# A change to a kernel

A Trainium2 kernel in raw Bass. Each change is traced through the code before it is run; then its result is given, and at the end why.

## The inputs

From the reference program:

~~~python
kernel_name = 'mk_conv_attn_hybrid_d2_conv_nhwc256_r4_ff904c'
~~~

The reference program's inputs, by name, type and shape:

~~~text
x: float32 [2, 16, 16, 64]
L0_conv_in_proj_w: float32 [64, 256]
L0_conv_conv_w: float32 [128, 128, 3, 3]
L0_conv_conv_b: float32 [128]
L0_conv_xproj_w: float32 [192, 128]
L0_conv_dt_w: float32 [4, 128, 16]
L0_conv_dt_b: float32 [4, 128]
L0_conv_A_logs: float32 [4, 128, 16]
L0_conv_Ds: float32 [4, 128]
L0_conv_out_proj_w: float32 [128, 64]
L1_attn_Wq: float32 [64, 64]
L1_attn_bq: float32 [64]
L1_attn_Wk: float32 [64, 64]
L1_attn_bk: float32 [64]
L1_attn_Wv: float32 [64, 64]
L1_attn_bv: float32 [64]
L1_ffn_router_w: float32 [8, 64]
L1_ffn_w1: float32 [8, 682, 64]
L1_ffn_w2: float32 [8, 64, 682]
L1_ffn_w3: float32 [8, 682, 64]
~~~

## The kernel

This version passes the check below. Parts that the changes do not touch are left out, as marked.

~~~python
import concourse.bass as bass
from concourse import mybir
from contextlib import ExitStack
FP32 = mybir.dt.float32
BF16 = mybir.dt.bfloat16
ALU = mybir.AluOpType
ACT = mybir.ActivationFunctionType
AX = mybir.AxisListType
B, H, W, C = 2, 16, 16, 64
L = H * W
T = B * L
P = 128
NT = T // P
D = 2 * C
N = 16
R = 16
K = 4
G = 32
E = 8
HID = 682
BODY = 4
LAG = 4
PAIRS = E // 2
STEPS = -(-2 * HID // P)
SHARED = HID // P
CUT = HID - SHARED * P
GROUPS = SHARED + 1
ORDER = [t for j in range(SHARED) for t in (j, SHARED + 1 + j)] + [SHARED]
TAPS = 9
WARM_UP = 8
GATED = 4 * BODY
QK_AT = 3 * N
DELTA_AT = [10, N + 11, 2 * N + 10]
TIMES_AT = [12, N + 13, 2 * N + 12]
REACH = 3
WIN = P + 4
NEG = -1.0e30
def hybrid_kernel(nc, x_grp, x_chan, x_tok, in_proj, conv_w, conv_b, xproj, dt_wb, a_logs, d_skip,
                  out_proj, w_qkv, w_router, w_up, w_down, out):
    ctx = ExitStack()
    with ctx:
        def sb(name, shape, dt=FP32):
            return ctx.enter_context(nc.sbuf_tensor(name, shape, dt))
        def sem(name):
            return ctx.enter_context(nc.semaphore(name))
        ps = ctx.enter_context(nc.psum_tensor("ps", [P, 8, 512], FP32))
# ... lines 47 to 52 left out
        w_xp = sb("w_xp", [D, K // 2, 2 * R + 4 * N])
        w_rep = sb("w_rep", [D, K, 3 * 2 * N])
# ... lines 55 to 69 left out
        sel_row = sb("sel_row", [3 * 2 * N, 2 * N], BF16)
# ... lines 71 to 78 left out
        xpad = sb("xpad", [D, B, H + 2, W + 2])
        zs = sb("zs", [D, T])
        u = sb("u", [D, K, T])
        d_cross = sb("d_cross", [D, K // 2, D])
        bc = sb("bc", [3 * 2 * N, 2, T], BF16)
        minus = sb("minus", [3 * 2 * N, 2 * 3 * 2 * N], BF16)
        left = sb("left", [3 * 2 * N, T])
        mid = sb("mid", [3 * 2 * N, T], BF16)
        delta = sb("delta", [D, K, T])
        du = sb("du", [D, 2, T])
        rings = sb("rings", [D, 4, BODY * T])
        da = rings[:, 0].rearrange("p (q b l) -> p q b l", q=BODY, b=B)
        hs, cs, hc = (rings[:, r].rearrange("p (q t) -> p q t", q=BODY) for r in (1, 2, 3))
        gated = rings[:].rearrange("p r (q t) -> p (r q) t", q=BODY)
        yg = sb("yg", [D, T])
        t1 = sb("t1", [P, NT, C])
        t2 = sb("t2", [P, NT, C])
        st = sb("st", [P, NT, 6])
        mv = sb("mv", [P, NT, 2])
# ... lines 98 to 125 left out
        gate = sb("gate", [P, NT, E])
        si = sb("si", [P, 2, T])
        ysb = sb("ysb", [P, T])
        gy = sb("gy", [P, NT, 2, C])
        acc = sb("acc", [P, NT, 2, C])
        res = sb("res", [P, NT, C])
# ... lines 132 to 136 left out
        stored = sem("stored")
        pool_step = sem("pool_step")
        dve_step = sem("dve_step")
        warm_set = sem("warm_set")
        dt_zero = sem("dt_zero")
        shared_zero = sem("shared_zero")
        pad_zero = sem("pad_zero")
        xp_in, dt_in = sem("xp_in"), sem("dt_in")
        xpT_ready, xpT_kept, comb_ready, comb_kept = (
            sem(n) for n in ("xpT_ready", "xpT_kept", "comb_ready", "comb_kept"))
        left_ready, mid_ready = sem("left_ready"), sem("mid_ready")
        da_zero = sem("da_zero")
        sd_ready, mr_ready, mrc_ready, mrc_copied, xn_ready = (
            sem(n) for n in ("sd_ready", "mr_ready", "mrc_ready", "mrc_copied", "xn_ready"))
        flip_ready = sem("flip_ready")
        xi_ready, xi_padded, conv_ready, u_ready, turned_ready, z_done = (
            sem(n) for n in ("xi_ready", "xi_padded", "conv_ready", "u_ready", "turned_ready", "z_done"))
        proj_ready, rest_ready, part_kept = (
            sem(n) for n in ("proj_ready", "rest_ready", "part_kept"))
        aexp_ready, aneg_ready, diag_ready = (sem(n) for n in ("aexp_ready", "aneg_ready", "diag_ready"))
        dt_ready, delta_ready, du_ready = (sem(n) for n in ("dt_ready", "delta_ready", "du_ready"))
        b_ready, b_used, c_ready, c_kept, da_ready, scanned, weighted, summed = (
            sem(n) for n in ("b_ready", "b_used", "c_ready", "c_kept", "da_ready", "scanned",
                             "weighted", "summed"))
# ... lines 161 to 166 left out
            sem(n) for n in ("qk_ready", "v_ready", "qk_kept_d", "qk_kept_a", "v_ones", "v_kept", "s_ready",
                             "mx_ready", "pr_ready"))
        prT_ready, prT_kept_a, prT_kept_d, o_ready, fd_kept_d, fd_kept_a = (
            sem(n) for n in ("prT_ready", "prT_kept_a", "prT_kept_d", "o_ready", "fd_kept_d", "fd_kept_a"))
        fT_ready, lo_ready, lsub_ready, le_ready = (
            sem(n) for n in ("fT_ready", "lo_ready", "lsub_ready", "le_ready"))
        y_half, y_turned, half_ready = (sem(n) for n in ("y_half", "y_turned", "half_ready"))
        acc_set = sem("acc_set")
        up_ready, silu_ready, glu_ready, down_done, y_kept, yT_ready, y_added = (
            sem(n) for n in ("up_ready", "silu_ready", "glu_ready", "down_done", "y_kept", "yT_ready",
                             "y_added"))
        def tile_rows(s):
            return min(P, 2 * HID - ORDER[s] * P)
        def groups_through(S):
            return GROUPS * (S // STEPS) + S % STEPS // 2 + 1
        block = ctx.enter_context(nc.Block())
        def driven(q):
            return ps[:, BANKS_IN[q], :]
        def wait(eng, s, value):
            if isinstance(value, int) and value <= 0:
                return
            eng.wait_ge(s, value)
        def states_loop(body):
            for k in range(K):
                for i in range(N // BODY):
                    body(k, i)
        BANK_B, BANK_XP, BANK_C, BANK_Y = 0, 2, 4, 6
        BANK_DT = 7
        BANKS_IN = (0, 1, 3, 7)
        BANK_XPT, BANK_COMB = 3, 4
        BANK_WARM = 4
        PRM_IN = 16 * 4
        BANK_H, BANK_O = 0, 6
        @block.sync
        def _(sp):
            sp.dma_start(xg[:], x_grp).then_inc(x_in, 16)
            sp.dma_start(xc[:], x_chan).then_inc(xc_in, 16)
            sp.dma_start(w_in[:], in_proj).then_inc(win_in, 16)
            sp.dma_start(w_xp[:], xproj).then_inc(xp_in, 16)
            sp.dma_start(w_conv[:], conv_w).then_inc(conv_in, 16)
            sp.dma_start(b_conv[:], conv_b).then_inc(prm_in, 16)
            sp.dma_start(a_log[:], a_logs).then_inc(prm_in, 16)
            sp.dma_start(dsk[:], d_skip).then_inc(prm_in, 16)
            sp.dma_start(b_dt[:], dt_wb[R].rearrange("k d -> d k"), allow_slow_non_contiguous=True).then_inc(prm_in, 16)
            sp.dma_start(xt[:], x_tok).then_inc(xt_in, 16)
            sp.dma_start(w_out[:], out_proj).then_inc(out_in, 16)
            sp.dma_start(wqkv[:], w_qkv).then_inc(qkv_in, 16)
            sp.dma_start(w_rt[:], w_router).then_inc(qkv_in, 16)
            def load_up(pair):
                for which in range(2):
                    sp.dma_start(wup[which * C:(which + 1) * C, pair], w_up[:, pair, which]).then_inc(up_in[pair], 16)
            def load_down(pair):
                first, second, to = w_down[2 * pair], w_down[2 * pair + 1], wdn[:, pair]
                own = P - CUT
                full = (HID - own) // P
                last = HID - own - full * P
                for dst, src in (
                        (to[:, 0:SHARED, :], first[0:SHARED * P].rearrange("(j p) c -> p j c", p=P)),
                        (to[0:CUT, SHARED, :], first[SHARED * P:HID]),
                        (to[CUT:P, SHARED + 1, :], second[0:own]),
                        (to[:, SHARED + 2:SHARED + 2 + full, :],
                         second[own:own + full * P].rearrange("(j p) c -> p j c", p=P)),
                        (to[0:last, SHARED + 2 + full, :], second[own + full * P:HID])):
                    sp.dma_start(dst, src).then_inc(down_in[pair], 16)
            sp.wait_ge(shared_zero, 1)
            for pair in range(PAIRS):
                load_up(pair)
                load_down(pair)
            for b in range(B):
                sp.wait_ge(half_ready, b + 1)
                sp.dma_start(out[:, 2 * b:2 * b + 2, :], res[:, 2 * b:2 * b + 2, :]).then_inc(stored, 16)
            sp.wait_ge(stored, 16 * B)
        @block.gpsimd
        def _(pool):
            done = [0]
            def step(ins):
                done[0] += 1
                ins.then_inc(pool_step, 1)
            def wait_steps():
                pool.wait_ge(pool_step, done[0])
            step(nc.gpsimd.memset(sel_grp[:], 0.0))
            step(nc.gpsimd.memset(ident[:], 0.0))
# ... lines 249 to 266 left out
            step(nc.gpsimd.affine_select(out=minus[:], in_=minus[:], compare_op=ALU.is_ge, fill=0.0,
                                         base=-2 * N, pattern=[[-2 * N, 2], [0, 6 * N]], channel_multiplier=1))
            pool.wait_ge(xp_in, 16)
            for k in range(K):
                half, odd = k // 2, k % 2
# ... lines 272 to 284 left out
            def times_u(k):
                pool.wait_ge(delta_ready, k + 1)
                if k == 2:
                    pool.wait_ge(turned_ready, 1)
                else:
                    pool.wait_ge(u_ready, (1, 2, 0, 3)[k])
                nc.gpsimd.tensor_tensor(du[:, k % 2, :], delta[:, k, :], u[:, k, :], ALU.mult).then_inc(du_ready, 1)
            def body(k, i):
                for q in range(BODY):
                    n = k * N + BODY * i + q
                    wait(pool, scanned, n + 1)
                    if q % 2 == 0:
                        wait(pool, c_kept, k * N // 2 + BODY // 2 * i + q // 2 + 1)
                    wait(pool, summed, n - BODY + 1)
                    nc.gpsimd.tensor_tensor(hc[:, q], hs[:, q], cs[:, q], ALU.mult).then_inc(weighted, 1)
                    if n in TIMES_AT:
                        times_u(k + 1)
            def by_columns(ap, inner):
                return ap.rearrange(f"p (b {inner}) -> p b w h", b=B, h=H, w=W)
            pool.wait_ge(u_ready, 1)
            nc.gpsimd.tensor_copy(by_columns(u[:, 2, :], "w h"), by_columns(u[:, 0, :], "h w")).then_inc(turned_ready, 1)
            times_u(0)
            states_loop(body)
        @block.scalar
        def _(act):
            nc.scalar.preload_act_table_set("sqrt_and_others")
            act.wait_ge(dt_zero, 1)
            for odd in range(2):
                act.dma_start(w_dt[odd * R:(odd + 1) * R].rearrange("r (h o) d -> r h o d", o=2)[:, :, odd],
                              dt_wb[0:R].rearrange("r (h o) d -> r h o d", o=2)[:, :, odd]).then_inc(dt_in, 16)
            act.wait_ge(dve_step, 3)
            nc.scalar.activation(sd_g[:], mr_g[:, 1:2], ACT.Sqrt).then_inc(sd_ready, 1)
            act.wait_ge(xpT_ready, K // 2)
            nc.scalar.activation(w_xpT[:].rearrange("r h c -> r (h c)"), ps[0:2 * R, BANK_XPT, 0:K // 2 * D], ACT.Copy).then_inc(xpT_kept, 1)
            nc.scalar.preload_act_table_set("silu_and_others")
            act.wait_ge(xi_ready, 1)
# ... lines 321 to 325 left out
            act.wait_ge(xi_ready, 2)
            nc.scalar.activation(zs[:], ps[:, 1, :], ACT.Silu).then_inc(z_done, 1)
            nc.scalar.preload_act_table_set("exp_and_others")
            act.wait_ge(prm_in, PRM_IN)
# ... lines 330 to 332 left out
            nc.scalar.activation(u[:, 0, :], ps[:, 2, :], ACT.Silu, bias=b_conv[:]).then_inc(u_ready, 1)
            def keep_part(k, part):
                if part == 0:
                    act.wait_ge(proj_ready, k + 1)
                else:
                    act.wait_ge(rest_ready, 2 * (k - 1) + part)
                nc.scalar.activation(bc[:, k % 2, :], ps[0:6 * N, BANK_XP, :], ACT.Copy).then_inc(part_kept, 1)
            def softplus(k):
                act.wait_ge(dt_ready, k + 1)
                nc.scalar.activation(delta[:, k, :], ps[:, BANK_XP if k else BANK_DT, :], ACT.Softplus, bias=b_dt[:, k:k + 1]).then_inc(delta_ready, 1)
            def keep_flipped(k):
                act.wait_ge(flip_ready, (k + 1) // 2)
                nc.scalar.activation(u[:, k, :], ps[:, BANK_XP, :], ACT.Copy).then_inc(u_ready, 1)
            nc.scalar.preload_act_table_set("softplus")
            softplus(0)
            nc.scalar.preload_act_table_set("exp_and_others")
            def body(k, i):
                if i == 0:
                    act.wait_ge(delta_ready, k + 1)
                for q in range(BODY):
                    n = k * N + BODY * i + q
                    wait(act, scanned, n - BODY + 1)
                    col = BODY * i + q
                    nc.scalar.activation(da[:, q, :, 1:L],
                                         delta[:, k, :].rearrange("p (b l) -> p b l", b=B)[:, :, 1:L], ACT.Exp,
                                         scale=a_neg[:, k * N + col:k * N + col + 1]).then_inc(da_ready, 1)
                    if q % 2:
                        g = k * N // 2 + BODY // 2 * i + q // 2
                        two = slice(q - 1, q + 1)
                        act.wait_ge(c_ready, g + 1)
                        wait(act, weighted, k * N + BODY * i + q - BODY + 1)
                        nc.scalar.activation(cs[:, two], ps[:, BANK_C:BANK_C + 2, :], ACT.Copy).then_inc(c_kept, 1)
                    if n in (1, N + 3):
                        keep_flipped(2 * k + 1)
                    elif n in (4, 6, 8):
                        keep_part(1, (n - 4) // 2)
                    elif n in (N + 5, N + 7, N + 9):
                        keep_part(2, (n - N - 5) // 2)
                    elif n in (2 * N + 4, 2 * N + 6, 2 * N + 8):
                        keep_part(3, (n - 2 * N - 4) // 2)
                    if n in DELTA_AT:
                        nc.scalar.preload_act_table_set("softplus")
                        softplus(k + 1)
                        nc.scalar.preload_act_table_set("exp_and_others")
                    if n == QK_AT + 1:
                        act.wait_ge(wqkT_ready, 2)
                        nc.scalar.activation(wqkT[:].rearrange("d j c -> d (j c)"), ps[0:C, BANK_XP, 0:2 * (C + 1)],
                                             ACT.Copy).then_inc(wqkT_kept, 1)
                    elif n == QK_AT + 3:
                        act.wait_ge(wqk_ready, 1)
                        nc.scalar.activation(w_qk[:], ps[0:C + 1, BANK_XP, 2 * P:2 * P + C + 1], ACT.Copy,
                                             scale=C ** -0.5).then_inc(wqk_kept, 1)
# ... lines 385 to 391 left out
            act.wait_ge(tnT_ready, 2)
            nc.scalar.activation(tnT[0:C, L:T], ps[0:C, 3, 0:L], ACT.Copy).then_inc(tnT_kept_a, 1)
            act.wait_ge(qk_ready, 2)
            nc.scalar.activation(qk[:, L:T], ps[0:C + 1, 2, 0:L], ACT.Copy).then_inc(qk_kept_a, 1)
            for t in range(NT):
                act.wait_ge(mx_ready, t // 2 + 1)
# ... lines 398 to 400 left out
            act.wait_ge(prT_ready, NT)
            nc.scalar.activation(prT[:, NT - 1], ps[:, NT - 1, 0:2 * P], ACT.Copy).then_inc(prT_kept_a, 1)
            nc.scalar.preload_act_table_set("sqrt_and_others")
            act.wait_ge(var_ready, 2 * NT)
            nc.scalar.activation(sd[:], mv[:, :, 1], ACT.Sqrt, bias=eps[:]).then_inc(sdt_ready, 1)
            nc.scalar.preload_act_table_set("silu_and_others")
            act.wait_ge(fT_ready, 2)
            nc.scalar.activation(fd[:, L:T], ps[:, 7, 0:L], ACT.Copy).then_inc(fd_kept_a, 1)
            def keep_pair(pair):
                act.wait_ge(down_done, GROUPS * (pair + 1))
                wait(act, yT_ready, pair)
                nc.scalar.activation(ysb[:], ps[:, BANK_O + pair % 2, :], ACT.Copy).then_inc(y_kept, 1)
            for pair in range(PAIRS):
                for s in range(STEPS):
                    S = STEPS * pair + s
                    rows = tile_rows(s)
                    act.wait_ge(up_ready, S + 1)
                    wait(act, glu_ready, S - 1)
                    nc.scalar.activation(si[0:rows, S % 2, :], ps[0:rows, BANK_H + 2 * (S % 3), :],
                                         ACT.Silu).then_inc(silu_ready, 1)
                    if S == 7:
                        nc.scalar.preload_act_table_set("exp_and_others")
                        act.wait_ge(lsub_ready, 1)
                        nc.scalar.activation(le[:], lo[:], ACT.Exp).then_inc(le_ready, 1)
                        nc.scalar.preload_act_table_set("silu_and_others")
                    if pair and s == 4:
                        keep_pair(pair - 1)
            act.wait_ge(down_done, GROUPS * PAIRS)
            act.wait_ge(yT_ready, PAIRS - 1)
            for b in range(B):
                nc.scalar.activation(ysb[:, b * L:(b + 1) * L], ps[:, BANK_O + (PAIRS - 1) % 2, b * L:(b + 1) * L],
                                     ACT.Copy).then_inc(y_half, 1)
        @block.vector
        def _(dve):
            done = [0]
            def chain(ins):
                done[0] += 1
                ins.then_inc(dve_step, 1)
                dve.wait_ge(dve_step, done[0])
            nc.vector.memset(warm[:], 0.0).then_inc(warm_set, 1)
            nc.vector.memset(w_dt[:], 0.0).then_inc(dt_zero, 1)
# ... lines 442 to 462 left out
            dve.wait_ge(prm_in, PRM_IN)
            dve.wait_ge(pool_step, 8)
            for half in range(K // 2):
                chain(nc.vector.tensor_scalar(d_cross[:, half, :], ident[:], dsk[:, 2 * half:2 * half + 1], None, ALU.mult))
                nc.vector.scalar_tensor_tensor(d_cross[:, half, :], flip[:], dsk[:, 2 * half + 1:2 * half + 2],
                                               d_cross[:, half, :], ALU.mult, ALU.add).then_inc(diag_ready, 1)
            def step(ins):
                done[0] += 1
                ins.then_inc(dve_step, 1)
                return done[0]
            def body(k, i):
                if i == 0:
                    dve.wait_ge(du_ready, k + 1)
                def times_b(q):
                    n = k * N + BODY * i + q
                    dve.wait_ge(b_ready, n + 1)
                    nc.vector.tensor_tensor(driven(q), driven(q), du[:, k % 2, :], ALU.mult).then_inc(b_used, 1)
                def scan(q):
                    n = k * N + BODY * i + q
                    dve.wait_ge(da_ready, n + 1)
                    dve.wait_ge(b_used, n + 1)
                    wait(dve, weighted, n - BODY + 1)
                    nc.vector.tensor_tensor_scan(hs[:, q, :], da[:, q].rearrange("p b l -> p (b l)"),
                                                 driven(q), 0.0, ALU.mult, ALU.add).then_inc(scanned, 1)
                times_b(0)
                for q in range(1, BODY):
                    times_b(q)
                    scan(q - 1)
                scan(BODY - 1)
            dve.wait_ge(aexp_ready, 1)
            nc.vector.tensor_scalar(a_neg[:], a_exp[:], -1.0, None, ALU.mult).then_inc(aneg_ready, 1)
            dve.wait_ge(proj_ready, 1)
            nc.vector.tensor_copy(bc[:, 0, :], ps[0:6 * N, BANK_B, :]).then_inc(part_kept, 1)
            dve.wait_ge(part_kept, 1)
            nc.vector.tensor_tensor(left[:], ps[0:6 * N, BANK_B, :], bc[:, 0, :], ALU.subtract).then_inc(left_ready, 1)
            dve.wait_ge(left_ready, 1)
            nc.vector.tensor_copy(mid[4 * N:6 * N], left[4 * N:6 * N]).then_inc(mid_ready, 1)
            nc.vector.tensor_copy(bc[2 * N:4 * N, 0, :], left[2 * N:4 * N]).then_inc(part_kept, 1)
            dve.wait_ge(mid_ready, 1)
            nc.vector.tensor_tensor(bc[4 * N:6 * N, 0, :], left[4 * N:6 * N], mid[4 * N:6 * N], ALU.subtract).then_inc(part_kept, 1)
            states_loop(body)
            dve.wait_ge(y_ready, 1)
            dve.wait_ge(z_done, 1)
            for b in range(B):
                one = slice(b * L, (b + 1) * L)
                nc.vector.tensor_tensor(yg[:, one], ps[:, BANK_Y, one], zs[:, one], ALU.mult).then_inc(yg_ready, 1)
            dve.wait_ge(xt_in, 16)
            def over(ap, n):
                return ap.unsqueeze(2).broadcast_to([P, ap.shape[1], n])
            def statistics(src, t):
                return step(nc.vector.bn_stats(st[:, t, :], src[:, t, :]))
            def layer_norm(src, turn, last):
                dve.wait_ge(dve_step, last)
                for t in range(NT):
                    aggregated = nc.vector.bn_aggr(mv[:, t, :], st[:, t, :])
# ... lines 518 to 543 left out
            for b in range(B):
                dve.wait_ge(s_ready, b + 1)
                nc.vector.tensor_reduce(nm[:, 2 * b:2 * b + 2], ps[:, 5 + b, 0:2 * WIN].rearrange("p (t l) -> p t l", t=2),
                                        AX.X, ALU.max, negate=True).then_inc(mx_ready, 1)
            dve.wait_ge(v_ready, 1)
            dve.wait_ge(v_ones, 1)
# ... lines 550 to 553 left out
            for b in range(B):
# ... lines 555 to 558 left out
                for t in (2 * b, 2 * b + 1):
                    normed = step(nc.vector.scalar_tensor_tensor(t2[:, t], o_b[:, t % 2, 0:C], rsum[:, t:t + 1], t1[:, t],
                                                                 ALU.mult, ALU.add))
                dve.wait_ge(dve_step, normed)
                for t in (2 * b, 2 * b + 1):
                    last = statistics(t2, t)
            layer_norm(t2, 2, last)
            dve.wait_ge(fT_ready, 1)
            nc.vector.tensor_copy(fd[:, 0:L], ps[:, 6, 0:L]).then_inc(fd_kept_d, 1)
            nc.vector.tensor_copy(acc[:, :, 0, :], t2[:]).then_inc(acc_set, 1)
            nc.vector.memset(acc[:, :, 1, :], 0.0).then_inc(acc_set, 1)
            def router_max():
                lps = ps[:, 7, 0:NT * E].rearrange("p (t e) -> p t e", t=NT)
                dve.wait_ge(lo_ready, NT)
                chain(nc.vector.tensor_reduce(g1[:], lps, AX.X, ALU.max))
                nc.vector.tensor_tensor(lo[:], lps, over(g1[:], E), ALU.subtract).then_inc(lsub_ready, 1)
            ranks = rank[:].unsqueeze(1).broadcast_to([P, NT, E])
            def softmax():
                dve.wait_ge(le_ready, 1)
                chain(nc.vector.tensor_reduce(g2[:], le[:], AX.X, ALU.add))
                chain(nc.vector.reciprocal(g3[:], g2[:]))
                chain(nc.vector.tensor_tensor(pb[:], le[:], over(g3[:], E), ALU.mult))
            def gate_step(S):
                if S == 8:
                    softmax()
                elif S == 9:
                    chain(nc.vector.tensor_reduce(m1[:], pb[:], AX.X, ALU.max))
                    chain(nc.vector.tensor_tensor(key[:], pb[:], over(m1[:], E), ALU.is_equal))
                elif S == 10:
                    chain(nc.vector.tensor_tensor(key[:], key[:], ranks, ALU.mult))
                    chain(nc.vector.tensor_reduce(g1[:], key[:], AX.X, ALU.max))
                elif S == 11:
                    chain(nc.vector.tensor_tensor(oh1[:], key[:], over(g1[:], E), ALU.is_equal))
                    chain(nc.vector.scalar_tensor_tensor(pb2[:], oh1[:], -4.0, pb[:], ALU.mult, ALU.add))
                elif S == 12:
                    chain(nc.vector.tensor_reduce(m2[:], pb2[:], AX.X, ALU.max))
                    chain(nc.vector.tensor_tensor(key[:], pb2[:], over(m2[:], E), ALU.is_equal))
                elif S == 13:
                    chain(nc.vector.tensor_tensor(key[:], key[:], ranks, ALU.mult))
                    chain(nc.vector.tensor_reduce(g1[:], key[:], AX.X, ALU.max))
                elif S == 14:
                    chain(nc.vector.tensor_tensor(oh2[:], key[:], over(g1[:], E), ALU.is_equal))
                    chain(nc.vector.tensor_tensor(oh1[:], oh1[:], oh2[:], ALU.add))
                elif S == 15:
                    chain(nc.vector.tensor_tensor(g2[:], m1[:], m2[:], ALU.add))
                    chain(nc.vector.tensor_scalar(g2[:], g2[:], 1e-9, None, ALU.add))
                elif S == 16:
                    chain(nc.vector.reciprocal(g3[:], g2[:]))
                    chain(nc.vector.tensor_tensor(pb[:], pb[:], over(g3[:], E), ALU.mult))
                elif S == 17:
                    chain(nc.vector.tensor_tensor(gate[:], oh1[:], pb[:], ALU.mult))
            def add_pair(pair):
                dve.wait_ge(yT_ready, pair + 1)
                g_ap = gate[:, :, 2 * pair:2 * pair + 2].unsqueeze(3).broadcast_to([P, NT, 2, C])
                nc.vector.tensor_tensor(gy[:], ps[:, BANK_O + pair % 2, :].rearrange("p (t e c) -> p t e c", t=NT, e=2),
                                        g_ap, ALU.mult).then_inc(y_added, 1)
                dve.wait_ge(y_added, 2 * pair + 1)
                nc.vector.tensor_tensor(acc[:], acc[:], gy[:], ALU.add).then_inc(y_added, 1)
                dve.wait_ge(y_added, 2 * pair + 2)
            dve.wait_ge(acc_set, 2)
            for pair in range(PAIRS):
                for s in range(STEPS):
                    S = STEPS * pair + s
# ... lines 622 to 624 left out
                        dve.wait_ge(down_done, groups_through(S - GATED))
                    nc.vector.tensor_tensor(gated[0:rows, S % GATED, :], ps[0:rows, BANK_H + 2 * (S % 3) + 1, :],
                                            si[0:rows, S % 2, :], ALU.mult).then_inc(glu_ready, 1)
                    if S == 2:
                        router_max()
                    gate_step(S)
                    if pair and s == 8:
                        add_pair(pair - 1)
                    if S == STEPS * PAIRS - 2:
                        chain(nc.vector.tensor_tensor(t1[:], acc[:, :, 0, :], acc[:, :, 1, :], ALU.add))
            for t in range(NT):
                dve.wait_ge(y_turned, t + 1)
                for e in range(2):
                    at = 2 * (PAIRS - 1) + e
                    one = nc.vector.scalar_tensor_tensor((t2, res)[e][:, t], ps[:, t, e * C:(e + 1) * C],
                                                         gate[:, t, at:at + 1], (t1, t2)[e][:, t], ALU.mult, ALU.add)
                    if e == 0:
                        chain(one)
                    elif t % 2:
                        one.then_inc(half_ready, 1)
        @block.tensor
        def _(pe):
            def keep_warm(count, bank=BANK_WARM):
                for _ in range(count):
                    nc.tensor.matmul(ps[:, bank, :], warm[:, 0:P], warm[:], start=True, stop=True)
            pe.wait_ge(warm_set, 1)
            keep_warm(WARM_UP)
            pe.wait_ge(xp_in, 16)
            pe.wait_ge(pool_step, 7)
            for half in range(K // 2):
                nc.tensor.transpose(ps[0:2 * R, BANK_XPT, half * D:(half + 1) * D], w_xp[:, half, 0:2 * R], ident[:]).then_inc(xpT_ready, 1)
            pe.wait_ge(mr_ready, 1)
            for b in range(B):
                last = nc.tensor.matmul(ps[0:C, 7, 2 * b:2 * b + 2], sel_grp[:, b].rearrange("p g c -> p (g c)"),
                                        mr_g[:], start=True, stop=True)
            last.then_inc(mrc_ready, 1)
            pe.wait_ge(dt_in, 32)
            pe.wait_ge(xpT_kept, 1)
            for half in range(K // 2):
                nc.tensor.matmul(ps[:, BANK_COMB, 2 * half * D:2 * (half + 1) * D], w_xpT[:, half, :],
                                 w_dt[:, 2 * half:2 * half + 2, :].rearrange("r k d -> r (k d)"), start=True,
                                 stop=True).then_inc(comb_ready, 1)
            pe.wait_ge(xn_ready, B)
            pe.wait_ge(win_in, 16)
            for half in range(2):
                nc.tensor.matmul(ps[:, half, :], w_in[:, half * D:(half + 1) * D], xn[:], start=True,
                                 stop=True).then_inc(xi_ready, 1)
            pe.wait_ge(xi_padded, B)
            pe.wait_ge(conv_in, 16)
            for tap in range(TAPS):
                last = nc.tensor.matmul(ps[:, 2, :], w_conv[:, tap, :],
                                        xpad[:, :, tap // 3:tap // 3 + H, tap % 3:tap % 3 + W],
                                        start=(tap == 0), stop=(tap == TAPS - 1))
            last.then_inc(conv_ready, 1)
            def project(k):
                nc.tensor.matmul(ps[0:6 * N, BANK_XP if k else BANK_B, :], w_rep[:, k, :], u[:, 2 * (k // 2), :], start=True,
                                 stop=True).then_inc(proj_ready, 1)
            def take_off(k, part):
                pe.wait_ge(part_kept, 3 * k + part)
                nc.tensor.matmul(ps[0:6 * N, BANK_XP if k else BANK_B, :], minus[:, 6 * N * (part - 1):6 * N * part],
                                 bc[:, k % 2, :], start=False, stop=True, skip_group_check=True).then_inc(rest_ready, 1)
            def dt_product(k):
                nc.tensor.matmul(ps[:, BANK_XP if k else BANK_DT, :], w_comb[:, k, :], u[:, 2 * (k // 2), :], start=True,
                                 stop=True).then_inc(dt_ready, 1)
            def skip(half):
                nc.tensor.matmul(ps[:, BANK_Y, :], d_cross[:, half, :], u[:, 2 * half, :], start=(half == 0), stop=False)
            def sum_state(q, n):
                wait(pe, weighted, n + 1)
                last_state = n == K * N - 1
                nc.tensor.matmul(ps[:, BANK_Y, :], ident[:], hc[:, q % BODY, :], start=False,
                                 stop=last_state).then_inc(y_ready if last_state else summed, 1)
            def body(k, i):
                if i == 0:
                    pe.wait_ge(part_kept, 3 * (k + 1))
                for q in range(BODY):
                    n = k * N + BODY * i + q
                    if n == 3:
                        pe.wait_ge(delta_ready, 1)
                    wait(pe, scanned, n - BODY + 1)
                    nc.tensor.matmul(driven(q),
                                     sel_row[:, BODY * i + q:BODY * i + q + 1].broadcast_to([6 * N, D]),
                                     bc[:, k % 2, :], start=True, stop=True).then_inc(b_ready, 1)
                    if q % 2 == 0:
                        wait(pe, c_kept, k * N // 2 + BODY // 2 * i + q // 2)
                        for p in (q, q + 1):
                            last = nc.tensor.matmul(ps[:, BANK_C + p % 2, :],
                                                    sel_row[:, N + BODY * i + p:N + BODY * i + p + 1].broadcast_to([6 * N, D]),
                                                    bc[:, k % 2, :], start=True, stop=True)
                        last.then_inc(c_ready, 1)
                    if n >= LAG:
                        sum_state(q - LAG, n - LAG)
                    if n == 2:
                        pe.wait_ge(turned_ready, 1)
                        skip(1)
                    elif n == 3:
                        pe.wait_ge(u_ready, 2)
                        project(1)
                    elif n in (5, 7):
                        take_off(1, (n - 3) // 2)
                    elif n == N + 1:
                        pe.wait_ge(delta_ready, 2)
                        flip_channels(1)
                    elif n == N + 4:
                        pe.wait_ge(u_ready, 3)
                        project(2)
                    elif n in (N + 6, N + 8):
                        take_off(2, (n - N - 4) // 2)
                    elif n == 2 * N + 2:
                        pe.wait_ge(delta_ready, 3)
                        project(3)
                    elif n in (2 * N + 5, 2 * N + 7):
                        take_off(3, (n - 2 * N - 3) // 2)
                    elif n + 1 in DELTA_AT:
                        pe.wait_ge(part_kept, 3 * (k + 2))
                        dt_product(k + 1)
                    elif n == QK_AT:
                        transpose_qk()
                    elif n == QK_AT + 2:
                        merge_qk()
            def transpose_qk():
                pe.wait_ge(delta_ready, K)
                pe.wait_ge(qkv_in, 32)
                for j in range(2):
                    nc.tensor.transpose(ps[0:C, BANK_XP, j * (C + 1):(j + 1) * (C + 1)], wqkv[:, j, :],
                                        ident[0:C + 1, 0:C + 1]).then_inc(wqkT_ready, 1)
            def merge_qk():
                pe.wait_ge(wqkT_kept, 1)
                nc.tensor.matmul(ps[0:C + 1, BANK_XP, 2 * P:2 * P + C + 1], wqkT[:, 0, :], wqkT[:, 1, :], start=True,
                                 stop=True).then_inc(wqk_ready, 1)
            def flip_channels(half):
                nc.tensor.matmul(ps[:, BANK_XP, :], flip[:], u[:, 2 * half, :], start=True, stop=True).then_inc(flip_ready, 1)
            pe.wait_ge(u_ready, 1)
            pe.wait_ge(pool_step, 13 + 6 * K)
            project(0)
            pe.wait_ge(comb_kept, 1)
            pe.wait_ge(mrc_copied, 1)
            dt_product(0)
            flip_channels(0)
            pe.wait_ge(z_done, 1)
            pe.wait_ge(diag_ready, K // 2)
            skip(0)
            states_loop(body)
            for n in range(K * N - LAG, K * N):
                sum_state(n, n)
            keep_warm(3)
            pe.wait_ge(out_in, 16)
            for b in range(B):
# ... lines 772 to 788 left out
            for b in range(B):
                if b == 0:
                    pe.wait_ge(tnT_kept, 2)
                else:
                    pe.wait_ge(tnT_kept_a, 1)
                nc.tensor.matmul(ps[0:C + 1, 2 * b, 0:L], w_qk[:], tnT[:, b * L:(b + 1) * L], start=True, stop=True).then_inc(qk_ready, 1)
            for b in range(B):
                if b == 0:
# ... lines 797 to 830 left out
            def router():
                for t in range(NT):
                    nc.tensor.matmul(ps[:, 7, t * E:(t + 1) * E], fd[0:C, t * P:(t + 1) * P], w_rt[:], start=True,
                                     stop=True).then_inc(lo_ready, 1)
            def ups(pair, s):
                S = STEPS * pair + s
                rows, at = tile_rows(s), ORDER[s] * P
                wait(pe, glu_ready, S - 2)
                for which in range(2):
                    weights = wup[which * C:(which + 1) * C, pair].rearrange("p e h -> p (e h)")
                    last = nc.tensor.matmul(ps[0:rows, BANK_H + 2 * (S % 3) + which, :], weights[:, at:at + rows],
                                            fd[which * C:(which + 1) * C, :], start=True, stop=True)
                last.then_inc(up_ready, 1)
            def downs(pair, j):
                pe.wait_ge(glu_ready, STEPS * pair + min(2 * j + 2, STEPS))
                if j == 0:
                    pe.wait_ge(down_in[pair], 16 * 5)
                    wait(pe, y_added, 2 * (pair - 2) + 1)
                    pe.wait_ge(lsub_ready, 1)
                for e in range(2):
                    s = min(2 * j + e, STEPS - 1)
                    rows = tile_rows(s)
                    tile = SHARED + e if s == STEPS - 1 else ORDER[s] + e
                    last = nc.tensor.matmul(ps[e * C:(e + 1) * C, BANK_O + pair % 2, :], wdn[0:rows, pair, tile, :],
                                            gated[0:rows, (STEPS * pair + s) % GATED, :], start=(j == 0), stop=(j == GROUPS - 1))
                last.then_inc(down_done, 1)
            def turn_pair(pair):
                pe.wait_ge(y_kept, pair + 1)
                for t in range(NT):
                    last = nc.tensor.transpose(ps[:, BANK_O + pair % 2, t * P:(t + 1) * P], ysb[:, t * P:(t + 1) * P],
                                               ident[:])
                last.then_inc(yT_ready, 1)
# ... lines 863 to 875 left out
                            turn_pair(pair - 1)
                        for j in range(GROUPS // 2):
                            downs(pair, j)
            for j in range(GROUPS // 2, GROUPS):
                downs(PAIRS - 1, j)
            for t in range(NT):
                pe.wait_ge(y_half, t // 2 + 1)
                nc.tensor.transpose(ps[:, t, 0:P], ysb[:, t * P:(t + 1) * P], ident[:]).then_inc(y_turned, 1)
def kernel(**inputs):
    import numpy as _np
    import concourse.bacc as _bacc
    from concourse import mybir as _mybir
    from concourse.bass_utils import run_bass_kernel_spmd as _run
    i = {n: _np.asarray(a) for n, a in inputs.items()}
    x = i["x"]
    tok = x.reshape(T, C)
    cw = i["L0_conv_conv_w"]
    laid = {
        "x_grp": x.reshape(B, L, G, 2).transpose(0, 2, 3, 1).reshape(B * G, 2 * L),
        "x_chan": tok.T,
        "x_tok": tok.reshape(NT, P, C).transpose(1, 0, 2),
        "in_proj": i["L0_conv_in_proj_w"],
        "conv_w": cw.transpose(1, 2, 3, 0).reshape(D, TAPS, D),
        "conv_b": i["L0_conv_conv_b"].reshape(D, 1),
        "xproj": i["L0_conv_xproj_w"].T.reshape(D, K // 2, 2 * R + 4 * N),
        "dt_wb": _np.concatenate([i["L0_conv_dt_w"].transpose(2, 0, 1), i["L0_conv_dt_b"][None]], axis=0),
        "a_logs": i["L0_conv_A_logs"].transpose(1, 0, 2).reshape(D, K * N),
        "d_skip": _np.stack([d[::-1] if k % 2 else d for k, d in enumerate(i["L0_conv_Ds"])], axis=1),
        "out_proj": i["L0_conv_out_proj_w"],
        "w_qkv": _np.stack([_np.concatenate([i[f"L1_attn_W{n}"].T, i[f"L1_attn_b{n}"][None]], axis=0) for n in "qkv"], axis=1),
        "w_router": i["L1_ffn_router_w"].T,
        "w_up": _np.stack([i[f"L1_ffn_{n}"].reshape(PAIRS, 2, HID, C).transpose(3, 0, 1, 2) for n in ("w1", "w3")], axis=2),
        "w_down": i["L1_ffn_w2"].transpose(0, 2, 1),
    }
    nc = _bacc.Bacc("TRN2", target_bir_lowering=False, num_devices=1)
    arrays, args = {}, []
    for name, a in laid.items():
        a = _np.ascontiguousarray(a)
        arrays[f"{name}_dram"] = a
        args.append(nc.dram_tensor(f"{name}_dram", a.shape, _mybir.dt.from_np(a.dtype), kind="ExternalInput").ap())
    args.append(nc.dram_tensor("out_dram", (P, NT, C), _mybir.dt.float32, kind="ExternalOutput").ap())
    hybrid_kernel(nc, *args)
    r = _run(nc, [arrays], core_ids=[0])
    return _np.asarray(r.results[0]["out_dram"]).transpose(1, 0, 2).reshape(B, H, W, C)
~~~

## The check

Each version is built for the chip and then run in the instruction-level simulator with its race detector on. The run must end, and the outputs must be finite and agree with the reference within bounds. A version can fail by a data race, a semaphore race, a deadlock, NaN or inf, wrong values, a read of memory that it has not written, or a refusal by the build. The simulator fills memory that was never written with NaN and refuses most reads of bytes that still belong to an earlier tile. The race detector takes semaphore waits and drains, with what follows from them, as order. Queue order serves between TensorE's matmuls and transposes, except in the row-tile case below; on another engine it does not order a compute instruction's write after an earlier compute instruction's read, whatever the distance. It also counts as data races, when nothing orders them, two engines on one PSUM bank and 32-partition quadrant, reads included; two matmuls from different row tiles of one tiling mode into one bank and quadrant; and two Pool instructions in which different Q7 cores both read or both write the same 16 partitions, the cores being counted from each operand's start partition. A wait on an engine's compute instruction covers its earlier compute instructions. Most reads of SBUF or PSUM bytes last written under another tensor's name are refused, padding included.

## Change 1, to the kernel above

~~~diff
--- before.py
+++ after.py
@@ -32,6 +32,7 @@
 QK_AT = 3 * N
 DELTA_AT = [10, N + 11, 2 * N + 10]
 TIMES_AT = [12, N + 13, 2 * N + 12]
+DIRECT = 3
 REACH = 3
 WIN = P + 4
 NEG = -1.0e30
@@ -82,8 +83,7 @@
         d_cross = sb("d_cross", [D, K // 2, D])
         bc = sb("bc", [3 * 2 * N, 2, T], BF16)
         minus = sb("minus", [3 * 2 * N, 2 * 3 * 2 * N], BF16)
-        left = sb("left", [3 * 2 * N, T])
-        mid = sb("mid", [3 * 2 * N, T], BF16)
+        left = sb("left", [2 * 2 * N, T])
         delta = sb("delta", [D, K, T])
         du = sb("du", [D, 2, T])
         rings = sb("rings", [D, 4, BODY * T])
@@ -144,7 +144,7 @@
         xp_in, dt_in = sem("xp_in"), sem("dt_in")
         xpT_ready, xpT_kept, comb_ready, comb_kept = (
             sem(n) for n in ("xpT_ready", "xpT_kept", "comb_ready", "comb_kept"))
-        left_ready, mid_ready = sem("left_ready"), sem("mid_ready")
+        left_ready, last_weighted = sem("left_ready"), sem("last_weighted")
         da_zero = sem("da_zero")
         sd_ready, mr_ready, mrc_ready, mrc_copied, xn_ready = (
             sem(n) for n in ("sd_ready", "mr_ready", "mrc_ready", "mrc_copied", "xn_ready"))
@@ -170,7 +170,7 @@
             sem(n) for n in ("prT_ready", "prT_kept_a", "prT_kept_d", "o_ready", "fd_kept_d", "fd_kept_a"))
         fT_ready, lo_ready, lsub_ready, le_ready = (
             sem(n) for n in ("fT_ready", "lo_ready", "lsub_ready", "le_ready"))
-        y_half, y_turned, half_ready = (sem(n) for n in ("y_half", "y_turned", "half_ready"))
+        y_piece, y_turned, half_ready = (sem(n) for n in ("y_piece", "y_turned", "half_ready"))
         acc_set = sem("acc_set")
         up_ready, silu_ready, glu_ready, down_done, y_kept, yT_ready, y_added = (
             sem(n) for n in ("up_ready", "silu_ready", "glu_ready", "down_done", "y_kept", "yT_ready",
@@ -190,7 +190,7 @@
             for k in range(K):
                 for i in range(N // BODY):
                     body(k, i)
-        BANK_B, BANK_XP, BANK_C, BANK_Y = 0, 2, 4, 6
+        BANK_XP, BANK_C, BANK_Y = 2, 4, 6
         BANK_DT = 7
         BANKS_IN = (0, 1, 3, 7)
         BANK_XPT, BANK_COMB = 3, 4
@@ -201,8 +201,8 @@
         def _(sp):
             sp.dma_start(xg[:], x_grp).then_inc(x_in, 16)
             sp.dma_start(xc[:], x_chan).then_inc(xc_in, 16)
+            sp.dma_start(w_xp[:], xproj).then_inc(xp_in, 16)
             sp.dma_start(w_in[:], in_proj).then_inc(win_in, 16)
-            sp.dma_start(w_xp[:], xproj).then_inc(xp_in, 16)
             sp.dma_start(w_conv[:], conv_w).then_inc(conv_in, 16)
             sp.dma_start(b_conv[:], conv_b).then_inc(prm_in, 16)
             sp.dma_start(a_log[:], a_logs).then_inc(prm_in, 16)
@@ -292,6 +292,8 @@
             def body(k, i):
                 for q in range(BODY):
                     n = k * N + BODY * i + q
+                    if n == K * N - 1:
+                        break
                     wait(pool, scanned, n + 1)
                     if q % 2 == 0:
                         wait(pool, c_kept, k * N // 2 + BODY // 2 * i + q // 2 + 1)
@@ -304,6 +306,11 @@
             pool.wait_ge(u_ready, 1)
             nc.gpsimd.tensor_copy(by_columns(u[:, 2, :], "w h"), by_columns(u[:, 0, :], "h w")).then_inc(turned_ready, 1)
             times_u(0)
+            pool.wait_ge(left_ready, 1)
+            nc.gpsimd.tensor_copy(bc[0:4 * N, 0, :], left[:]).then_inc(part_kept, 1)
+            pool.wait_ge(part_kept, 2)
+            nc.gpsimd.tensor_tensor(bc[2 * N:4 * N, 0, :], left[2 * N:4 * N], bc[2 * N:4 * N, 0, :], ALU.subtract).then_inc(part_kept, 1)
+            pool.wait_ge(part_kept, 3)
             states_loop(body)
         @block.scalar
         def _(act):
@@ -427,9 +434,9 @@
                         keep_pair(pair - 1)
             act.wait_ge(down_done, GROUPS * PAIRS)
             act.wait_ge(yT_ready, PAIRS - 1)
-            for b in range(B):
-                nc.scalar.activation(ysb[:, b * L:(b + 1) * L], ps[:, BANK_O + (PAIRS - 1) % 2, b * L:(b + 1) * L],
-                                     ACT.Copy).then_inc(y_half, 1)
+            for t in range(NT):
+                nc.scalar.activation(ysb[:, t * P:(t + 1) * P], ps[:, BANK_O + (PAIRS - 1) % 2, t * P:(t + 1) * P],
+                                     ACT.Copy).then_inc(y_piece, 1)
         @block.vector
         def _(dve):
             done = [0]
@@ -492,15 +499,14 @@
             dve.wait_ge(aexp_ready, 1)
             nc.vector.tensor_scalar(a_neg[:], a_exp[:], -1.0, None, ALU.mult).then_inc(aneg_ready, 1)
             dve.wait_ge(proj_ready, 1)
-            nc.vector.tensor_copy(bc[:, 0, :], ps[0:6 * N, BANK_B, :]).then_inc(part_kept, 1)
+            nc.vector.tensor_copy(bc[:, 0, :], ps[0:6 * N, BANK_XP, :]).then_inc(part_kept, 1)
             dve.wait_ge(part_kept, 1)
-            nc.vector.tensor_tensor(left[:], ps[0:6 * N, BANK_B, :], bc[:, 0, :], ALU.subtract).then_inc(left_ready, 1)
-            dve.wait_ge(left_ready, 1)
-            nc.vector.tensor_copy(mid[4 * N:6 * N], left[4 * N:6 * N]).then_inc(mid_ready, 1)
-            nc.vector.tensor_copy(bc[2 * N:4 * N, 0, :], left[2 * N:4 * N]).then_inc(part_kept, 1)
-            dve.wait_ge(mid_ready, 1)
-            nc.vector.tensor_tensor(bc[4 * N:6 * N, 0, :], left[4 * N:6 * N], mid[4 * N:6 * N], ALU.subtract).then_inc(part_kept, 1)
+            nc.vector.tensor_tensor(left[:], ps[0:4 * N, BANK_XP, :], bc[0:4 * N, 0, :], ALU.subtract).then_inc(left_ready, 1)
             states_loop(body)
+            dve.wait_ge(scanned, K * N)
+            dve.wait_ge(c_kept, K * N // 2)
+            dve.wait_ge(summed, K * N - BODY)
+            nc.vector.tensor_tensor(hc[:, BODY - 1], hs[:, BODY - 1], cs[:, BODY - 1], ALU.mult).then_inc(last_weighted, 1)
             dve.wait_ge(y_ready, 1)
             dve.wait_ge(z_done, 1)
             for b in range(B):
@@ -628,20 +634,22 @@
                     if S == 2:
                         router_max()
                     gate_step(S)
-                    if pair and s == 8:
+                    if pair and s == 7:
                         add_pair(pair - 1)
-                    if S == STEPS * PAIRS - 2:
+                    if pair == PAIRS - 1 and s == 7:
                         chain(nc.vector.tensor_tensor(t1[:], acc[:, :, 0, :], acc[:, :, 1, :], ALU.add))
-            for t in range(NT):
-                dve.wait_ge(y_turned, t + 1)
-                for e in range(2):
-                    at = 2 * (PAIRS - 1) + e
-                    one = nc.vector.scalar_tensor_tensor((t2, res)[e][:, t], ps[:, t, e * C:(e + 1) * C],
-                                                         gate[:, t, at:at + 1], (t1, t2)[e][:, t], ALU.mult, ALU.add)
-                    if e == 0:
-                        chain(one)
-                    elif t % 2:
-                        one.then_inc(half_ready, 1)
+            def gate_last(t, e):
+                at = 2 * (PAIRS - 1) + e
+                return nc.vector.scalar_tensor_tensor((t2, res)[e][:, t], ps[:, t, e * C:(e + 1) * C], gate[:, t, at:at + 1],
+                                                      (t1, t2)[e][:, t], ALU.mult, ALU.add)
+            for b in range(B):
+                for t in (2 * b, 2 * b + 1):
+                    dve.wait_ge(y_turned, t + 1)
+                    last = step(gate_last(t, 0))
+                dve.wait_ge(dve_step, last)
+                for t in (2 * b, 2 * b + 1):
+                    done_half = gate_last(t, 1)
+                done_half.then_inc(half_ready, 1)
         @block.tensor
         def _(pe):
             def keep_warm(count, bank=BANK_WARM):
@@ -653,17 +661,20 @@
             pe.wait_ge(pool_step, 7)
             for half in range(K // 2):
                 nc.tensor.transpose(ps[0:2 * R, BANK_XPT, half * D:(half + 1) * D], w_xp[:, half, 0:2 * R], ident[:]).then_inc(xpT_ready, 1)
+            keep_warm(1, 5)
             pe.wait_ge(mr_ready, 1)
             for b in range(B):
                 last = nc.tensor.matmul(ps[0:C, 7, 2 * b:2 * b + 2], sel_grp[:, b].rearrange("p g c -> p (g c)"),
                                         mr_g[:], start=True, stop=True)
             last.then_inc(mrc_ready, 1)
+            keep_warm(2, 5)
             pe.wait_ge(dt_in, 32)
             pe.wait_ge(xpT_kept, 1)
             for half in range(K // 2):
                 nc.tensor.matmul(ps[:, BANK_COMB, 2 * half * D:2 * (half + 1) * D], w_xpT[:, half, :],
                                  w_dt[:, 2 * half:2 * half + 2, :].rearrange("r k d -> r (k d)"), start=True,
                                  stop=True).then_inc(comb_ready, 1)
+            keep_warm(1, 5)
             pe.wait_ge(xn_ready, B)
             pe.wait_ge(win_in, 16)
             for half in range(2):
@@ -677,11 +688,11 @@
                                         start=(tap == 0), stop=(tap == TAPS - 1))
             last.then_inc(conv_ready, 1)
             def project(k):
-                nc.tensor.matmul(ps[0:6 * N, BANK_XP if k else BANK_B, :], w_rep[:, k, :], u[:, 2 * (k // 2), :], start=True,
+                nc.tensor.matmul(ps[0:6 * N, BANK_XP, :], w_rep[:, k, :], u[:, 2 * (k // 2), :], start=True,
                                  stop=True).then_inc(proj_ready, 1)
             def take_off(k, part):
                 pe.wait_ge(part_kept, 3 * k + part)
-                nc.tensor.matmul(ps[0:6 * N, BANK_XP if k else BANK_B, :], minus[:, 6 * N * (part - 1):6 * N * part],
+                nc.tensor.matmul(ps[0:6 * N, BANK_XP, :], minus[:, 6 * N * (part - 1):6 * N * part],
                                  bc[:, k % 2, :], start=False, stop=True, skip_group_check=True).then_inc(rest_ready, 1)
             def dt_product(k):
                 nc.tensor.matmul(ps[:, BANK_XP if k else BANK_DT, :], w_comb[:, k, :], u[:, 2 * (k // 2), :], start=True,
@@ -689,22 +700,28 @@
             def skip(half):
                 nc.tensor.matmul(ps[:, BANK_Y, :], d_cross[:, half, :], u[:, 2 * half, :], start=(half == 0), stop=False)
             def sum_state(q, n):
-                wait(pe, weighted, n + 1)
                 last_state = n == K * N - 1
+                if last_state:
+                    pe.wait_ge(last_weighted, 1)
+                else:
+                    pe.wait_ge(weighted, n + 1)
                 nc.tensor.matmul(ps[:, BANK_Y, :], ident[:], hc[:, q % BODY, :], start=False,
                                  stop=last_state).then_inc(y_ready if last_state else summed, 1)
             def body(k, i):
-                if i == 0:
+                if i == 0 and k:
                     pe.wait_ge(part_kept, 3 * (k + 1))
                 for q in range(BODY):
                     n = k * N + BODY * i + q
-                    if n == 3:
+                    if n == DIRECT - 1:
+                        pe.wait_ge(part_kept, 3)
+                    elif n == DIRECT:
                         pe.wait_ge(delta_ready, 1)
-                    wait(pe, scanned, n - BODY + 1)
-                    nc.tensor.matmul(driven(q),
-                                     sel_row[:, BODY * i + q:BODY * i + q + 1].broadcast_to([6 * N, D]),
-                                     bc[:, k % 2, :], start=True, stop=True).then_inc(b_ready, 1)
-                    if q % 2 == 0:
+                    if n >= DIRECT:
+                        wait(pe, scanned, n - BODY + 1)
+                        nc.tensor.matmul(driven(q),
+                                         sel_row[:, BODY * i + q:BODY * i + q + 1].broadcast_to([6 * N, D]),
+                                         bc[:, k % 2, :], start=True, stop=True).then_inc(b_ready, 1)
+                    if q % 2 == 0 and n:
                         wait(pe, c_kept, k * N // 2 + BODY // 2 * i + q // 2)
                         for p in (q, q + 1):
                             last = nc.tensor.matmul(ps[:, BANK_C + p % 2, :],
@@ -754,13 +771,22 @@
             def flip_channels(half):
                 nc.tensor.matmul(ps[:, BANK_XP, :], flip[:], u[:, 2 * half, :], start=True, stop=True).then_inc(flip_ready, 1)
             pe.wait_ge(u_ready, 1)
-            pe.wait_ge(pool_step, 13 + 6 * K)
-            project(0)
+            def direct(bank, column):
+                return nc.tensor.matmul(ps[:, bank, :], w_rep[:, 0, column:column + 1].broadcast_to([D, D]), u[:, 0, :],
+                                        start=True, stop=True)
             pe.wait_ge(comb_kept, 1)
             pe.wait_ge(mrc_copied, 1)
             dt_product(0)
+            pe.wait_ge(pool_step, 13 + 6 * K)
+            project(0)
+            pe.wait_ge(z_done, 1)
+            for n in range(DIRECT):
+                direct(BANKS_IN[n], n).then_inc(b_ready, 1)
+            for p in range(2):
+                last = direct(BANK_C + p, N + p)
+            last.then_inc(c_ready, 1)
+            pe.wait_ge(left_ready, 1)
             flip_channels(0)
-            pe.wait_ge(z_done, 1)
             pe.wait_ge(diag_ready, K // 2)
             skip(0)
             states_loop(body)
@@ -879,7 +905,7 @@
             for j in range(GROUPS // 2, GROUPS):
                 downs(PAIRS - 1, j)
             for t in range(NT):
-                pe.wait_ge(y_half, t // 2 + 1)
+                pe.wait_ge(y_piece, t + 1)
                 nc.tensor.transpose(ps[:, t, 0:P], ysb[:, t * P:(t + 1) * P], ident[:]).then_inc(y_turned, 1)
 def kernel(**inputs):
     import numpy as _np
~~~

### Trace

1. Hunks in order.
- DIRECT = 3 is new. `left` shrinks to 64 partitions; `mid` goes.
- `mid_ready` becomes `last_weighted`, `y_half` becomes `y_piece`. BANK_B goes, so project(0) targets bank 2.
- SP issues the w_xp load before w_in.
- Pool: breaks at n = 63, and makes two of the three parts of `bc[:, 0]`.
- ACT: copies the last `ysb` in 4 pieces.
- DVE: a shorter split, the product for state 63, add_pair at s = 7, the t1 sum at pair 3 s = 7, and a regrouped tail.
- PE: keep_warm into bank 5, sum_state's wait, body's skipped matmuls, `direct`, a new prologue order, and the y_piece waits.

2. Does the split still mean the same? N = 16, so `bc` has 96 rows in three blocks of 32. The old blocks were high, middle, low. Now DVE writes the high part in all 96 rows and `left` = value - high for rows 0:64. Pool writes bf16(left) into rows 0:64, then rows 32:64 become left - bf16(left). The blocks are middle, low, high. The selector matmul adds the three blocks, as take_off's parts for k > 0 also imply. The sum is unchanged. The lines that fill `sel_row` and `w_rep` are left out.

3. Ordering of the split. DVE waits `part_kept` 1 before reading `bc`. Pool waits `left_ready` 1, which comes after that read. The Pool copy starts at partition 0 and the subtract at 32, so different Q7 cores touch rows 32:64. The Trainium skill's GPSIMD page asks for a wait on the producer's completion, and `pool.wait_ge(part_kept, 2)` is that wait. Value 2 needs DVE's increment and the copy's; ACT's first part_kept increment needs proj_ready 2, which follows PE's wait for 3. No other increments can meet the value. Both Pool operands are in SBUF.

4. Does PE read `bc` too early? The k = 0 wait at i = 0 is gone. At n = 0, `if q % 2 == 0 and n` skips C and n < DIRECT skips B. n = 1 has no matmul. At n = 2, `pe.wait_ge(part_kept, 3)` precedes the first `bc` read, the C pair for states 2 and 3. At n = 3 the B matmul follows. take_off(1, 1) waits part_kept 4. Closed.

5. Are the `direct` values and counts right? The stationary operand is w_rep[:, 0, column] broadcast to [128, 128] in fp32, and the moving operand is u[:, 0]. Every output row is projection `column`. Columns 0, 1, 2 are B of states 0 to 2; 16 and 17 are C of states 0 and 1. b_ready gets 3 and the n = 3 matmul makes 4, matching DVE's n + 1. c_ready gets 1 for pair 0 and n = 2 makes 2, matching g + 1. `w_rep` is covered by `pe.wait_ge(pool_step, 13 + 6 * K)`, now ahead of project(0) and `direct`.

6. Are the banks that `direct` overwrites free? Bank 0: xi is padded out before the conv by `xi_padded` B. Bank 1: `z_done`. Bank 3: `xpT_kept` 1. Bank 4: `comb_kept` 1. Bank 5 held only warm-up output; its next matmul starts a fresh group in TensorE order. Some prologue readers are in left-out lines, but no printed one uses bank 5. Bank 7's dt_product(0) keeps its `mrc_copied` wait, and the Pool wait and project(0) moved after it.

7. Bank 2. The conv result is read by ACT before u_ready 1, then project(0) writes rows 0:96. DVE reads them twice, the second ending in left_ready. flip_channels(0) now has `pe.wait_ge(left_ready, 1)` before it, which covers the earlier DVE copy. ACT's keep_flipped(1) gives u_ready 2, which PE awaits before project(1). No overlap.

8. Can the new prologue deadlock? PE waits z_done (ACT, needs xi_ready 2), then left_ready (DVE, needs proj_ready 1 and aexp_ready), then diag_ready (earlier on DVE). At n = 2 it waits for Pool, which needs delta_ready 1; softplus(0) needs dt_ready 1, already issued. At n = 2 c_kept 1 is also needed: ACT at n = 1 needs c_ready 1, from `direct`. ACT's keep_flipped then needs flip_ready 1, issued before the loop. All progress.

9. Middle trip, n = 20: PE waits scanned 17, writes bank 0, the C pair waits c_kept 10, and sum_state(16) waits weighted 17. Unchanged.

10. State 63. Pool breaks after n = 62 with weighted = 63. Printed waits peak at 60 on ACT and DVE and 63 in PE's sum_state(62). The last sum waits `last_weighted` 1. DVE waits scanned 64 for its own scan, c_kept 32 for ACT's copy, and summed 60, the increment of sum 59, the last reader of `hc[:, 3]`. Pool's write for 59 precedes that sum. summed 60 is produced inside body at n = 63, with no need of DVE's product. Closed, without a cycle.

11. Can rings be reused as `gated` while Pool still reads? DVE waits y_ready; PE's sum 62 had waited weighted 63, so Pool's last product is finished. DVE's own product reads hs and cs, and y_ready comes after last_weighted. Closed.

12. add_pair at s = 7. First case: pair 1, S = 18. `gate` is written at S = 17 through `chain`, so it is complete, with one step of slack. Does `yT_ready` cause a cycle? DVE blocks after glu_ready 19. ups at s = 10 needs glu_ready S - 2 = 19, so PE can issue every up of the pair. ACT's keep_pair at s = 4 needs silu 15 and the earlier downs. The three downs printed after turn_pair need at most six glus of the pair. turn_pair's exact position is in left-out lines, but anywhere after the ups of s = 5 in this pair what it and these downs wait for is reachable.

13. t1 at pair 3, s = 7: add_pair(2) runs just before and ends with `dve.wait_ge(y_added, 2 * pair + 2)`, that is 6. acc then holds pairs 0 to 2. The remaining pair 3 is added in the tail. downs(2, 0) and downs(3, 0) need y_added 1 and 3, produced in the previous pair.

14. Tail. For b = 0, t = 0, 1: `step(gate_last(t, 0))` writes t2; the wait on dve_step covers both before gate_last(t, 1) reads t2. half_ready sits on the t = 1 (then t = 3) instruction and covers the earlier one. SP's b + 1 fits. y_piece reaches 4, PE waits t + 1. Transposes go to banks 0 to 3, whose readers ended by glu_ready 44, awaited in the last downs; ACT reads bank 7 meanwhile. ysb reuse is covered by yT_ready 3.

15. keep_warm in bank 5 starts after warm_set. The DMA swap only changes issue order; each load has its own semaphore.

16. No fault is found. The riskiest new access is PE's selector read of Pool-made `bc[:, 0]`, closed by `pe.wait_ge(part_kept, 3)` at n = 2; next is flip_channels(0) over bank 2, closed by the left_ready wait. What remains open is only left-out lines. The forecast is a pass.

Verdict before the run: it passes the check (chance of passing: 90 in 100).

### Result

The version passed the check.

## Why change 1 passed

A near version failed with a data race:

~~~text
PsumBankConflict: PSUM bank conflict (core 0): DVE READ(ps) and the earlier Activation READ(ps) both use PSUM bank 5, partitions 0-31, and nothing orders them: the earlier instruction is Activation instruction #122 and engine DVE is only synchronized with Activation instructions through #121.
Prior Instruction I-695 : ACT Activation wait:S[weighted]>=60 out=[dt.float32@rings_set+5120:[[8192, 128], [1, 1024]]] in=[dt.float32@ps_set+2048:[[4096, 128], [1, 1024]], 0, 1, 0] func=ActivationFunctionType.Copy  update:S[c_kept]++1
[cut]
~~~

From that version to this one:

~~~diff
--- before.py
+++ after.py
@@ -505,7 +505,7 @@
             states_loop(body)
             dve.wait_ge(scanned, K * N)
-            dve.wait_ge(c_ready, K * N // 2)
+            dve.wait_ge(c_kept, K * N // 2)
             dve.wait_ge(summed, K * N - BODY)
-            nc.vector.tensor_tensor(hc[:, BODY - 1], hs[:, BODY - 1], ps[:, BANK_C + 1, :], ALU.mult).then_inc(last_weighted, 1)
+            nc.vector.tensor_tensor(hc[:, BODY - 1], hs[:, BODY - 1], cs[:, BODY - 1], ALU.mult).then_inc(last_weighted, 1)
             dve.wait_ge(y_ready, 1)
             dve.wait_ge(z_done, 1)
~~~

The easiest place to break is state 63, whose product moves from Pool to DVE. Pool leaves with `if n == K * N - 1: break`, and DVE multiplies `hs[:, BODY - 1]` by `cs[:, BODY - 1]`. The second operand is ACT's SBUF copy of the C pair, guarded by `dve.wait_ge(c_kept, K * N // 2)`, which is 32.

The near version waited for `c_ready` 32 and read `ps[:, BANK_C + 1, :]`, bank 5, itself. `c_ready` shows only that PE wrote the pair. ACT's last copy, I-695 with wait `weighted` >= 60 (48 + 12 + 3 - 4 + 1), reads banks 4 and 5 and increments `c_kept`. The message says DVE was synchronized through Activation #121, not #122, so two reads of one bank were unordered. The deciding rule is the check's and the message's: two engines on one PSUM bank and quadrant conflict, reads included. The Trainium skill's PSUM page reports the same for the chip; the near version there is not run.

This version takes the operand from SBUF after the copy is finished. `dve.wait_ge(summed, K * N - BODY)`, 60, protects the reused `hc` slot, and PE's last sum waits `last_weighted` 1.

The trace in hindsight. The forecast was right. Step 10 decided it: scanned 64, `c_kept` 32 and summed 60 stand before the product, and summed 60 comes from PE at n = 63 without needing that product. It did not discuss a direct bank 5 read, which this version does not make. Step 7 is false in one detail: of rows 0:96 it says "DVE reads them twice", but the second read is `ps[0:4 * N, BANK_XP, :]`, rows 0:64; the `left_ready` wait still closes it. Steps 2, 6 and 12 leaned partly on left-out lines (selector contents, prologue readers, position of `turn_pair`). The pass settles those doubts for the simulator.

To carry over. When one product is moved to another engine, check that its waits cover the instruction that made the operand and, for an operand in PSUM, every other engine's earlier access to that bank and quadrant, reads included; a wait on the PSUM writer does not by itself order it against another engine still reading that bank.
